# A change to a kernel

A Trainium2 kernel in raw Bass. Each change is traced through the code before it is run; then its result is given, and at the end why.

## The inputs

The reference program's inputs, by name, type and shape:

~~~text
x: float32 [16, 256, 512]
ctx_2048: float32 [16, 256, 512]
g_xattn: float32 [1]
g_ffn: float32 [1]
L0_xattn_time_decay: float32 [512]
L0_xattn_time_first: float32 [512]
L0_ffn_W1: float32 [2048, 512]
L0_ffn_W2: float32 [512, 2048]
L0_ffn_W3: float32 [2048, 512]
~~~

## The kernel

This version passes the check below.

~~~python
from contextlib import ExitStack
import numpy as np
import concourse.bass as bass
from concourse import mybir
F32 = mybir.dt.float32
F16 = mybir.dt.float16
BF16 = mybir.dt.bfloat16
I32 = mybir.dt.int32
ALU = mybir.AluOpType
ACT = mybir.ActivationFunctionType
P = 128
B, T, D, H = 16, 256, 512, 2048
TOK = 512
NB = TOK // T
CHUNKS = B * T // TOK
RUNS = CHUNKS + 1
KT = D // P
SLOTS = H // P
LAG = 2
HBUF = 4
EPS = 1e-5
F16_MAX = 65504.0
RSQRT_MAGIC = float(0x5F3759DF)
NEWTON = 3
LN_STEPS = 2 + 3 * NEWTON
WP = 4
PW = H // WP
FLYS = (3, 2, 2, 3)
STAT_STEP = [(0, 1), (2, 0), (11, 1), (13, 0)]
FRONT1_END = 11
SPLIT_SLOT = {1: 6, 2: 7, 4: 8, 6: 9, 8: 10, 10: 11}
LO_ON_VECTOR = (2, 3, 4, 5, 7, 9, 11)
def flamingo_block(nc, x_in, v_in, tdf_in, gx_in, gf_in, w1_in, w3_in, w2_in, had_in, out):
    with ExitStack() as ctx:
        def sb(name, shape, dt):
            return ctx.enter_context(nc.sbuf_tensor(name, shape, dt))
        def ps(name, shape):
            return ctx.enter_context(nc.psum_tensor(name, shape, F32))
        def sem(name):
            return ctx.enter_context(nc.semaphore(name))
        w1h, w1l = sb("w1h", [P, WP, KT, PW], F16), sb("w1l", [P, WP, KT, PW], BF16)
        w3h, w3l = sb("w3h", [P, WP, KT, PW], F16), sb("w3l", [P, WP, KT, PW], BF16)
        w2h, w2l = sb("w2h", [P, KT, SLOTS, P], F16), sb("w2l", [P, KT, SLOTS, P], BF16)
        xin = sb("xin", [P, KT, TOK], F32)
        v = sb("v", [P, KT, TOK], F32)
        x1 = sb("x1", [P, 2, KT, TOK], F32)
        xc = sb("xc", [P, KT, TOK], F32)
        ea = sb("ea", [P, KT, TOK], F32)
        eb = sb("eb", [P, KT, TOK], F32)
        bv = sb("bv", [P, KT, TOK], F32)
        psum2 = sb("psum2", [P, 2, TOK], F32)
        var_eps = sb("var_eps", [P, TOK], F32)
        rstd = sb("rstd", [P, TOK], F32)
        newton_tmp = sb("newton_tmp", [P, TOK], F32)
        xn = sb("xn", [P, 2, KT * TOK], F32)
        xnh = [xn[:, par, 0:KT * TOK // 2].bitcast(F16).rearrange("p (k n) -> p k n", k=KT)
               for par in range(2)]
        xnl = [xn[:, par, KT * TOK // 2:].bitcast(BF16).rearrange("p (k n) -> p k n", k=KT)
               for par in range(2)]
        work = sb("work", [P, 9 * TOK], F32)
        th = work[:, 0:2 * TOK].rearrange("p (b n) -> p b n", b=2)
        hf = work[:, 2 * TOK:4 * TOK].rearrange("p (b n) -> p b n", b=2)
        hh = work[:, 4 * TOK:6 * TOK].bitcast(F16).rearrange("p (b n) -> p b n", b=HBUF)
        hl = work[:, 6 * TOK:8 * TOK].bitcast(BF16).rearrange("p (b n) -> p b n", b=HBUF)
        ug = work[:, 8 * TOK:9 * TOK]
        had = sb("hadamard", [P, 2, P], F32)
        ones = sb("ones", [P, P], F32)
        cc = sb("cc", [P, 6, KT], F32)
        td, tf, exp_td, decay, bias_a, bias_b = (cc[:, i, :] for i in range(6))
        gt = sb("gt", [P, 4], F32)
        def last_pieces(w):
            return w[:, WP // 2:, :, :].rearrange("p a k n -> p (a k n)").bitcast(F32)
        raw = [x1[:, 1, :, :].rearrange("p k n -> p (k n)"), xn[:, 1, :],
               work[:, 0:4 * TOK], work[:, 4 * TOK:8 * TOK]]
        fw = [(last_pieces(w3h), last_pieces(w3l)), (last_pieces(w1h), last_pieces(w1l))]
        po = ps("po", [P, KT, TOK])
        pg = ps("pg", [P, TOK])
        pl = ps("pl", [P, TOK])
        pst = ps("pst", [P, 2, TOK])
        x_half, v_half = ([sem(f"{name}_half{h}") for h in range(2)] for name in "xv")
        x_loaded, v_loaded = sem("x_loaded"), sem("v_loaded")
        const_loaded, had_loaded = sem("const_loaded"), sem("had_loaded")
        raw_loaded = [sem(f"raw_loaded{i}") for i in range(4)]
        out_stored = [sem("out_stored0"), sem("out_stored1")]
        ones_set, biases = sem("ones_set"), sem("biases")
        cst_exp, cst_tanh, cst_decay = sem("cst_exp"), sem("cst_tanh"), sem("cst_decay")
        had_mm = sem("had_mm")
        had_read = sem("had_read")
        fly_add, fly_sub = sem("fly_add"), sem("fly_sub")
        raw_hi, raw_clamped = sem("raw_hi"), sem("raw_clamped")
        raw_lo_vector, raw_lo_pool = sem("raw_lo_vector"), sem("raw_lo_pool")
        pair_sum, chan_sum = sem("pair_sum"), sem("chan_sum")
        stat = sem("stat")
        centred, squared, normed = sem("centred"), sem("squared"), sem("normed")
        newton = sem("newton")
        exp_a, exp_b = sem("exp_a"), sem("exp_b")
        weighed = sem("weighed")
        scan_b, scan_a = sem("scan_b"), sem("scan_a")
        num_done, den_done = sem("num_done"), sem("den_done")
        rec_done, y_done, x1_done = sem("rec_done"), sem("y_done"), sem("x1_done")
        xn_hi, xn_lo = sem("xn_hi"), sem("xn_lo")
        gate, lin, down = sem("gate"), sem("lin"), sem("down")
        tanhed, gated, hidden = sem("tanhed"), sem("gated"), sem("hidden")
        hid_hi, hid_lo = sem("hid_hi"), sem("hid_lo")
        final = sem("final")
        down_tail, tail_stored = sem("down_tail"), sem("tail_stored")
        def wait(eng, s, count):
            if not isinstance(count, int) or count > 0:
                eng.wait_ge(s, count)
        class Run:
            def __init__(self, r, par=0, turn=0):
                self.r, self.par, self.turn = r, par, turn
                self.half = isinstance(r, int) and r < 2
                self.cols = slice(r * T, r * T + T) if self.half else slice(0, TOK)
                self.n = T if self.half else TOK
                self.batches = (r,) if self.half else range(NB)
            def previous(self):
                return Run(0) if self.half else Run(self.r - 1, 1 - self.par)
            def tile(self, j):
                return self.r * SLOTS + (j + 1)
            def downs(self, j):
                if self.half and self.r == 0:
                    return j + 1
                return self.r * SLOTS + (j + 1 - LAG)
            def nth(self, k, of):
                return self.r * of + (k + 1)
        def run_loop(eng, body, last=RUNS - 1):
            with eng.Fori(0, (last - 2) // 2) as i:
                for k in range(2):
                    body(Run(i * 2 + (2 + k), 1 - k, i))
        def front_steps(run, j):
            if not run.half:
                ahead = Run(run.r + 1, 1 - run.par, run.turn)
                return [(ahead, j)]
            at, start, end = run.r * SLOTS + j, FRONT1_END + 1, 2 * SLOTS - 1
            return ([(Run(1), e) for e in range(SLOTS) if e * FRONT1_END // (SLOTS - 1) == at] +
                    [(Run(2, 1), e) for e in range(SLOTS)
                     if start + e * (end - start) // (SLOTS - 1) == at])
        pieces = [("w1", 0), ("w3", 0)] + [("w2", q) for q in range(KT)]
        pieces += [(w, p) for p in range(1, WP) for w in ("w1", "w3")]
        W2_0, LATE = 2, 2 + KT
        place = [2, 3] + [0, 1] * (len(pieces) // 2 - 1)
        loads = [place[:n + 1].count(place[n]) for n in range(len(pieces))]
        parts = {"w1": (w1h, w1l), "w3": (w3h, w3l), "w2": (w2h, w2l)}
        def wait_split(eng, n):
            on_vector = sum(m < n for m in LO_ON_VECTOR)
            wait(eng, raw_lo_vector, on_vector)
            wait(eng, raw_lo_pool, n - on_vector)
        def hi_of(n):
            return parts[pieces[n][0]][0][:, pieces[n][1], :, :].rearrange("p a b -> p (a b)")
        def lo_of(n):
            return parts[pieces[n][0]][1][:, pieces[n][1], :, :].rearrange("p a b -> p (a b)")
        def split_source(n):
            q = n - W2_0
            return fw[q % 2][FLYS[q] % 2] if pieces[n][0] == "w2" else raw[place[n]]
        def weights_lo(eng, n, done):
            eng.wait_ge(raw_clamped, n + 1)
            eng.tensor_tensor(lo_of(n), split_source(n), hi_of(n), ALU.subtract).then_inc(done, 1)
        def butterfly(eng, q, stage, op, half, done):
            if stage == 0:
                eng.wait_ge(had_read, KT * q + KT)
                if q >= 2:
                    wait_split(eng, W2_0 + q - 1)
            else:
                eng.wait_ge(fly_add, sum(FLYS[:q]) + stage)
                eng.wait_ge(fly_sub, sum(FLYS[:q]) + stage)
            src, dst = (fw[q % 2][(stage + i) % 2] for i in range(2))
            inner = P << (FLYS[q] - 1 - stage)
            a = src.rearrange("p (o h i) -> p o h i", h=2, i=inner)
            b = dst.rearrange("p (o h i) -> p o h i", h=2, i=inner)
            eng.tensor_tensor(b[:, :, half, :], a[:, :, 0, :], a[:, :, 1, :], op).then_inc(done, 1)
        block = ctx.enter_context(nc.Block())
        @block.sync
        def _(sp):
            raw_in = {"w1": w1_in, "w3": w3_in, "w2": w2_in}
            def load_weights(n):
                if W2_0 + 2 <= n < LATE + 2:
                    sp.wait_ge(had_mm, KT * (n - W2_0 - 1))
                elif n >= LATE + 2:
                    wait_split(sp, n - 1)
                w, p = pieces[n]
                sp.dma_start(raw[place[n]], raw_in[w][p]).then_inc(raw_loaded[place[n]], 16)
            def load_half(dst, src, half, loaded):
                cols = slice(half * T, half * T + T)
                sp.dma_start(dst[:, :, cols], src[0][:, :, cols]).then_inc(loaded[half], 16)
            def load(c):
                sp.wait_ge(x1_done, c * KT + KT)
                sp.dma_start(xin[:, :, :], x_in[c]).then_inc(x_loaded, 16)
                sp.wait_ge(num_done, c * KT + KT)
                sp.dma_start(v[:, :, :], v_in[c]).then_inc(v_loaded, 16)
            def store(c, par):
                sp.wait_ge(final, c * KT + KT)
                sp.dma_start(out[c], x1[:, par, :, :]).then_inc(out_stored[par], 16)
            def steady(run):
                store(run.r - 2, 1 - run.par)
                load(run.r + 1)
            load_half(xin, x_in, 0, x_half)
            load_weights(0)
            sp.dma_start(cc[:, 0:2, :], tdf_in).then_inc(const_loaded, 16)
            sp.dma_start(gt[:, 0:1], gx_in.partition_broadcast(P)).then_inc(const_loaded, 16)
            sp.dma_start(gt[:, 1:2], gf_in.partition_broadcast(P)).then_inc(const_loaded, 16)
            sp.dma_start(had[:, :, :], had_in).then_inc(had_loaded, 16)
            load_weights(W2_0)
            load_weights(1)
            load_half(v, v_in, 0, v_half)
            load_weights(W2_0 + 1)
            load_half(xin, x_in, 1, x_half)
            load_half(v, v_in, 1, v_half)
            for n in range(W2_0 + 2, LATE):
                load_weights(n)
            for n in range(LATE, len(pieces)):
                load_weights(n)
            load(1)
            load(2)
            run_loop(sp, steady, last=RUNS - 3)
            steady(Run(RUNS - 3, 1))
            store(CHUNKS - 3, 1)
            store(CHUNKS - 2, 0)
            for d in range(KT):
                sp.wait_ge(final, CHUNKS * KT - KT + d + 1)
                sp.dma_start(out[CHUNKS - 1][:, d, :], x1[:, 1, d, :]).then_inc(tail_stored, 16)
            sp.wait_ge(out_stored[0], 16 * (CHUNKS // 2))
            sp.wait_ge(out_stored[1], 16 * (CHUNKS // 2 - 1))
            sp.wait_ge(tail_stored, 16 * KT)
        @block.tensor
        def _(pe):
            def statistic(run, k):
                bank = pst[:, k % 2, run.cols]
                if run.half:
                    if k == 0:
                        pe.wait_ge(x_half[run.r], 16)
                    elif k == 2:
                        pe.wait_ge(x1_done, run.nth(KT - 1, KT))
                    else:
                        pe.wait_ge(squared, run.nth(k // 2, 2))
                    src = (xin, eb, x1[:, 0, :, :], eb)[k][:, :, run.cols]
                    for t in range(KT):
                        mm = pe.matmul(bank, ones[:, :], src[:, t, :], start=(t == 0),
                                       stop=(t == KT - 1))
                    mm.then_inc(stat, 1)
                else:
                    pe.wait_ge(chan_sum, run.nth(k, 4) - 8)
                    if k % 2 == 0:
                        pe.wait_ge(centred, run.nth(k // 2, 2) - 1)
                    pe.matmul(bank, ones[:, :], psum2[:, 0, :], start=True, stop=True).then_inc(stat, 1)
            def hadamard(q, g):
                bits = KT - 1 if FLYS[q] == 2 else KT // 2
                n = W2_0 + q
                pe.wait_ge(raw_loaded[place[n]], 16 * loads[n])
                if True:
                    wait(pe, had_read, KT * (q - 1) + g + 1)
                    sources = [s for s in range(KT) if (s ^ g) & ~bits == 0]
                    for s in sources:
                        negated = bin(g & s & bits).count("1") % 2
                        mm = pe.matmul(po[:, g, :], had[:, negated, :],
                                       raw[place[n]][:, s * TOK:(s + 1) * TOK],
                                       start=(s == sources[0]), stop=(s == sources[-1]))
                    mm.then_inc(had_mm, 1)
            def up(run, j, wh, wl, bank, freed, done):
                wait(pe, freed, run.tile(j - 1))
                piece, col = j // (PW // P), j % (PW // P) * P
                for k in range(KT):
                    hi, lo = wh[:, piece, k, col:col + P], wl[:, piece, k, col:col + P]
                    nh, nl = xnh[run.par][:, k, run.cols], xnl[run.par][:, k, run.cols]
                    pe.matmul(bank[:, 0:run.n], hi, nh, start=(k == 0), stop=False)
                    pe.matmul(bank[:, 0:run.n], hi, nl, start=False, stop=False)
                    mm = pe.matmul(bank[:, 0:run.n], lo, nh, start=False, stop=(k == KT - 1))
                mm.then_inc(done, 1)
            def down_tile(run, j, d):
                b, first = j % HBUF, j == 0 and not (run.half and run.r == 1)
                acc, h, l = po[:, d, run.cols], hh[:, b, run.cols], hl[:, b, run.cols]
                pe.matmul(acc, w2h[:, d, j, :], h, start=first, stop=False, skip_group_check=True)
                pe.matmul(acc, w2h[:, d, j, :], l, start=False, stop=False, skip_group_check=True)
                return pe.matmul(acc, w2l[:, d, j, :], h, start=False, stop=(j == SLOTS - 1),
                                 skip_group_check=True)
            def down_product(run, j):
                pe.wait_ge(hid_hi, run.tile(j))
                pe.wait_ge(hid_lo, run.tile(j))
                for d in range(KT):
                    if j == 0 and not run.half:
                        pe.wait_ge(final, run.nth(d, KT) - 2 * KT)
                    mm = down_tile(run, j, d)
                mm.then_inc(down, 1)
            def ffn(run, front=True):
                pe.wait_ge(xn_hi, run.nth(0, 1))
                pe.wait_ge(xn_lo, run.nth(0, 1))
                for j in range(SLOTS):
                    steps = front_steps(run, j) if front else []
                    if run.half and run.r == 0:
                        if j % (PW // P) == 0:
                            wait_split(pe, LATE + 2 * (j * P // PW) if j else W2_0)
                        if j == LAG:
                            wait_split(pe, LATE)
                    up(run, j, w1h, w1l, pg, gated, gate)
                    for ahead, step in steps:
                        if (step, 0) in STAT_STEP:
                            statistic(ahead, STAT_STEP.index((step, 0)))
                    up(run, j, w3h, w3l, pl, hidden, lin)
                    for ahead, step in steps:
                        if (step, 1) in STAT_STEP:
                            statistic(ahead, STAT_STEP.index((step, 1)))
                    if j >= LAG:
                        down_product(run, j - LAG)
                    elif not run.half:
                        down_product(run.previous(), SLOTS - LAG + j)
            pe.wait_ge(ones_set, 1)
            statistic(Run(0), 0)
            statistic(Run(0), 1)
            pe.wait_ge(had_loaded, 16)
            for q in range(2):
                for g in range(KT):
                    hadamard(q, g)
            hadamard(2, 0)
            statistic(Run(0), 2)
            hadamard(2, 1)
            statistic(Run(0), 3)
            hadamard(2, 2)
            hadamard(2, 3)
            for g in range(KT):
                hadamard(3, g)
            ffn(Run(0))
            ffn(Run(1))
            run_loop(pe, ffn)
            last = Run(RUNS - 1, 1)
            ffn(last, front=False)
            for d in range(KT):
                for j in range(SLOTS - LAG, SLOTS):
                    pe.wait_ge(hid_hi, last.tile(j))
                    pe.wait_ge(hid_lo, last.tile(j))
                    mm = down_tile(last, j, d)
                mm.then_inc(down_tail, 1)
        @block.scalar
        def _(act):
            def squares(run, k):
                act.wait_ge(centred, run.nth(k, 2))
                act.activation(eb[:, :, run.cols], xc[:, :, run.cols], ACT.Square).then_inc(squared, 1)
            def exps(run, e, bias, done):
                act.wait_ge(normed, run.nth(0, 2))
                for k in range(KT):
                    act.activation(e[:, k, run.cols], xc[:, k, run.cols], ACT.Exp,
                                   bias=bias[:, k:k + 1]).then_inc(done, 1)
            def norm_hi(run):
                act.wait_ge(normed, run.nth(1, 2))
                if not run.half:
                    act.wait_ge(lin, run.tile(-1) - SLOTS)
                act.copy(xnh[run.par][:, :, run.cols], xc[:, :, run.cols]).then_inc(xn_hi, 1)
            def tanh(run, j):
                act.wait_ge(gate, run.tile(j))
                wait(act, gated, run.tile(j - 2))
                act.activation(th[:, j % 2, 0:run.n], pg[:, 0:run.n], ACT.Tanh,
                               scale=0.5).then_inc(tanhed, 1)
            def weights_hi(n):
                if pieces[n][0] == "w2":
                    flown = sum(FLYS[:n - W2_0 + 1])
                    act.wait_ge(fly_add, flown)
                    act.wait_ge(fly_sub, flown)
                else:
                    act.wait_ge(raw_loaded[place[n]], 16 * loads[n])
                if n == LATE + 2:
                    wait_split(act, LATE)
                act.copy(hi_of(n), split_source(n)).then_inc(raw_hi, 1)
            def read_hadamard(q):
                if q >= 2:
                    act.wait_ge(fly_add, sum(FLYS[:q - 1]))
                    act.wait_ge(fly_sub, sum(FLYS[:q - 1]))
                    if FLYS[q - 2] % 2 == 0:
                        wait_split(act, W2_0 + q - 1)
                for g in range(KT):
                    act.wait_ge(had_mm, KT * q + g + 1)
                    act.mul(fw[q % 2][0][:, g * TOK:(g + 1) * TOK], po[:, g, :],
                            float(0.5 / np.sqrt(H))).then_inc(had_read, 1)
            def front_step(run, step):
                if step == 0:
                    squares(run, 0)
                elif step == 3:
                    exps(run, ea, bias_a, exp_a)
                    exps(run, eb, bias_b, exp_b)
                elif step == 11:
                    squares(run, 1)
                elif step == 14:
                    norm_hi(run)
            def ffn(run, front=True):
                for j in range(SLOTS):
                    tanh(run, j)
                    if run.half and run.r == 0:
                        if j == 0:
                            weights_hi(LATE - 1)
                        if j in SPLIT_SLOT:
                            weights_hi(SPLIT_SLOT[j])
                    for ahead, step in front_steps(run, j) if front else []:
                        front_step(ahead, step)
            act.wait_ge(const_loaded, 48)
            act.activation(exp_td, td, ACT.Exp).then_inc(cst_exp, 1)
            act.activation(gt[:, 2:4], gt[:, 0:2], ACT.Tanh).then_inc(cst_tanh, 1)
            act.wait_ge(cst_exp, 1)
            act.activation(decay, exp_td, ACT.Exp, scale=-1.0).then_inc(cst_decay, 1)
            act.wait_ge(biases, 2)
            weights_hi(0)
            squares(Run(0), 0)
            weights_hi(1)
            read_hadamard(0)
            exps(Run(0), eb, bias_b, exp_b)
            exps(Run(0), ea, bias_a, exp_a)
            read_hadamard(1)
            squares(Run(0), 1)
            weights_hi(2)
            read_hadamard(2)
            norm_hi(Run(0))
            weights_hi(3)
            weights_hi(4)
            read_hadamard(3)
            ffn(Run(0))
            ffn(Run(1))
            run_loop(act, ffn)
            ffn(Run(RUNS - 1, 1), front=False)
        @block.vector
        def _(dve):
            def centre(run, k):
                dve.wait_ge(stat, run.nth(2 * k, 4))
                if k == 0:
                    wait(dve, xn_hi, run.r)
                    wait(dve, xn_lo, run.r)
                else:
                    dve.wait_ge(x1_done, run.nth(KT - 1, KT))
                src = (xin if k == 0 else x1[:, run.par, :, :])[:, :, run.cols]
                mean = pst[:, 0:1, run.cols].to_broadcast([P, KT, run.n])
                dve.tensor_tensor(xc[:, :, run.cols], src, mean, ALU.subtract).then_inc(centred, 1)
            def rsqrt(run, k):
                base = run.r * (2 * LN_STEPS)
                at = k * LN_STEPS
                ve, rs, nt = (buf[:, 0:run.n] for buf in (var_eps, rstd, newton_tmp))
                dve.wait_ge(stat, run.nth(2 * k + 1, 4))
                dve.tensor_scalar(ve, pst[:, 1, run.cols], EPS, None, ALU.add).then_inc(newton, 1)
                dve.wait_ge(newton, base + (at + 1))
                dve.tensor_scalar(rs.bitcast(I32), ve.bitcast(I32), -0.5, RSQRT_MAGIC,
                                  ALU.mult, ALU.add).then_inc(newton, 1)
                for s in range(NEWTON):
                    step = at + 2 + 3 * s
                    dve.wait_ge(newton, base + step)
                    dve.tensor_tensor(nt, rs, rs, ALU.mult).then_inc(newton, 1)
                    dve.wait_ge(newton, base + (step + 1))
                    dve.scalar_tensor_tensor(out=nt, in0=nt, scalar=-0.5, in1=ve,
                                             op0=ALU.mult, op1=ALU.mult).then_inc(newton, 1)
                    dve.wait_ge(newton, base + (step + 2))
                    dve.scalar_tensor_tensor(out=rs, in0=nt, scalar=1.5, in1=rs,
                                             op0=ALU.add, op1=ALU.mult).then_inc(newton, 1)
            def normalise(run, k):
                dve.wait_ge(newton, run.nth(k, 2) * LN_STEPS)
                dve.wait_ge(squared, run.nth(k, 2))
                scale = rstd[:, 0:run.n].unsqueeze(1).to_broadcast([P, KT, run.n])
                dve.tensor_tensor(xc[:, :, run.cols], xc[:, :, run.cols], scale,
                                  ALU.mult).then_inc(normed, 1)
            def weigh(run):
                if run.half:
                    dve.wait_ge(v_half[run.r], 16)
                else:
                    dve.wait_ge(v_loaded, run.r * 16 - 16)
                cols = run.cols
                dve.wait_ge(exp_b, run.nth(KT - 1, KT))
                dve.tensor_tensor(bv[:, :, cols], eb[:, :, cols], v[:, :, cols],
                                  ALU.mult).then_inc(weighed, 1)
                dve.wait_ge(exp_a, run.nth(KT - 1, KT))
                dve.tensor_tensor(v[:, :, cols], ea[:, :, cols], v[:, :, cols],
                                  ALU.mult).then_inc(weighed, 1)
            def scan(run, buf, done):
                dve.wait_ge(weighed, run.nth(1, 2))
                for k in range(KT):
                    for b in run.batches:
                        seq = buf[:, k, b * T:(b + 1) * T]
                        last = dve.tensor_tensor_scan(seq, decay[:, k:k + 1].to_broadcast([P, T]), seq,
                                                      0.0, ALU.mult, ALU.add)
                    last.then_inc(done, 1)
            def reciprocal(run, k):
                dve.wait_ge(den_done, run.nth(k, KT))
                dve.reciprocal(eb[:, k, run.cols], eb[:, k, run.cols]).then_inc(rec_done, 1)
            def residual(run, k):
                dve.wait_ge(y_done, run.nth(k, KT))
                if k == 0 and not run.half:
                    wait_split(dve, len(pieces))
                dve.scalar_tensor_tensor(out=x1[:, run.par, k, run.cols], in0=bv[:, k, run.cols],
                                         scalar=gt[:, 2:3], in1=xin[:, k, run.cols], op0=ALU.mult,
                                         op1=ALU.add).then_inc(x1_done, 1)
            def norm_lo(run):
                dve.wait_ge(xn_hi, run.nth(0, 1))
                dve.tensor_tensor(xnl[run.par][:, :, run.cols], xc[:, :, run.cols],
                                  xnh[run.par][:, :, run.cols], ALU.subtract).then_inc(xn_lo, 1)
            def gate_times(run, j):
                wait(dve, hidden, run.tile(j - 1))
                dve.wait_ge(tanhed, run.tile(j))
                dve.scalar_tensor_tensor(out=ug[:, 0:run.n], in0=th[:, j % 2, 0:run.n], scalar=1.0,
                                         in1=pg[:, 0:run.n], op0=ALU.add,
                                         op1=ALU.mult).then_inc(gated, 1)
            def times_lin(run, j):
                dve.wait_ge(lin, run.tile(j))
                dve.wait_ge(gated, run.tile(j))
                wait(dve, hid_lo, run.tile(j - 2))
                dve.tensor_tensor(hf[:, j % 2, run.cols], ug[:, 0:run.n], pl[:, 0:run.n],
                                  ALU.mult).then_inc(hidden, 1)
            def hidden_hi(run, j):
                if not run.half or j >= HBUF:
                    dve.wait_ge(down, run.downs(j - HBUF))
                dve.wait_ge(hidden, run.tile(j))
                dve.tensor_scalar(hh[:, j % HBUF, run.cols], hf[:, j % 2, run.cols], F16_MAX, -F16_MAX,
                                  ALU.min, ALU.max).then_inc(hid_hi, 1)
            def finish(c, par, d, done, count):
                dve.wait_ge(done, count)
                dve.scalar_tensor_tensor(out=x1[:, par, d, :], in0=po[:, d, :], scalar=gt[:, 3:4],
                                         in1=x1[:, par, d, :], op0=ALU.mult,
                                         op1=ALU.add).then_inc(final, 1)
            def clamp(n):
                dve.wait_ge(raw_hi, n + 1)
                dve.tensor_scalar(hi_of(n), hi_of(n), F16_MAX, -F16_MAX, ALU.min,
                                  ALU.max).then_inc(raw_clamped, 1)
            def sums(q, stage):
                butterfly(dve, q, stage, ALU.add, 0, fly_add)
            def front_step_early(run, step):
                if step == 3:
                    normalise(run, 0)
                if 7 <= step <= 10:
                    reciprocal(run, step - 7)
                if step == 14:
                    normalise(run, 1)
            def front_step_late(run, step):
                if step == 0:
                    centre(run, 0)
                elif step == 2:
                    rsqrt(run, 0)
                elif step == 4:
                    weigh(run)
                elif step == 5:
                    scan(run, ea, scan_b)
                elif step == 6:
                    scan(run, v, scan_a)
                    if not isinstance(run.r, int):
                        dve.wait_ge(out_stored[run.par], run.turn * 16 + 16)
                elif 7 <= step <= 10:
                    residual(run, step - 7)
                elif step == 11:
                    centre(run, 1)
                elif step == 13:
                    rsqrt(run, 1)
                elif step == 14:
                    norm_lo(run)
            def ffn(run, front=True):
                for j in range(SLOTS):
                    steps = front_steps(run, j) if front else []
                    if j == LAG and not run.half:
                        for d in range(KT):
                            finish(run.r - 2, 1 - run.par, d, down, run.downs(-1))
                    gate_times(run, j)
                    if j > 0:
                        hidden_hi(run, j - 1)
                    elif not run.half or run.r > 0:
                        hidden_hi(run.previous(), SLOTS - 1)
                    if run.half and run.r == 0 and j in SPLIT_SLOT:
                        clamp(SPLIT_SLOT[j])
                    for ahead, step in steps[:1]:
                        front_step_early(ahead, step)
                    times_lin(run, j)
                    if run.half and run.r == 0 and j == 0:
                        for stage in range(FLYS[-1]):
                            sums(KT - 1, stage)
                        clamp(LATE - 1)
                        weights_lo(dve, LATE - 1, raw_lo_vector)
                    for ahead, step in steps[:1]:
                        front_step_late(ahead, step)
                    for ahead, step in steps[1:]:
                        front_step_early(ahead, step)
                        front_step_late(ahead, step)
                    if run.half and run.r == 0 and SPLIT_SLOT.get(j) in LO_ON_VECTOR:
                        weights_lo(dve, SPLIT_SLOT[j], raw_lo_vector)
            dve.memset(ones[:, :], 1.0 / D).then_inc(ones_set, 1)
            dve.wait_ge(const_loaded, 48)
            dve.tensor_scalar(bias_a, tf, -1.0, 0.0, ALU.mult, ALU.min).then_inc(biases, 1)
            dve.tensor_scalar(bias_b, tf, 0.0, None, ALU.min).then_inc(biases, 1)
            dve.wait_ge(cst_tanh, 1)
            dve.wait_ge(cst_decay, 1)
            a = Run(0)
            centre(a, 0)
            clamp(0)
            rsqrt(a, 0)
            normalise(a, 0)
            clamp(1)
            sums(0, 0)
            weigh(a)
            scan(a, ea, scan_b)
            scan(a, v, scan_a)
            for k in range(KT):
                reciprocal(a, k)
            sums(0, 1)
            for k in range(KT):
                residual(a, k)
            sums(0, 2)
            centre(a, 1)
            sums(1, 0)
            sums(1, 1)
            rsqrt(a, 1)
            normalise(a, 1)
            clamp(2)
            norm_lo(a)
            weights_lo(dve, 2, raw_lo_vector)
            sums(2, 0)
            clamp(3)
            weights_lo(dve, 3, raw_lo_vector)
            sums(2, 1)
            clamp(4)
            weights_lo(dve, 4, raw_lo_vector)
            ffn(a)
            ffn(Run(1))
            run_loop(dve, ffn)
            last = Run(RUNS - 1, 1)
            ffn(last, front=False)
            hidden_hi(last, SLOTS - 1)
            for d in range(KT):
                finish(CHUNKS - 1, 1, d, down_tail, d + 1)
        @block.gpsimd
        def _(pool):
            def channel_sum(run, k):
                if k == 0:
                    pool.wait_ge(x_loaded, run.r * 16 - 16)
                elif k == 2:
                    pool.wait_ge(x1_done, run.nth(KT - 1, KT))
                else:
                    pool.wait_ge(squared, run.nth(k // 2, 2))
                pool.wait_ge(stat, run.nth(k, 4) - 1)
                src = (xin[:, :, :], eb[:, :, :], x1[:, run.par, :, :], eb[:, :, :])[k]
                pool.tensor_tensor(psum2[:, :, :], src[:, 0:2, :], src[:, 2:4, :],
                                   ALU.add).then_inc(pair_sum, 1)
                pool.wait_ge(pair_sum, run.nth(k, 4) - 8)
                pool.tensor_tensor(psum2[:, 0, :], psum2[:, 0, :], psum2[:, 1, :],
                                   ALU.add).then_inc(chan_sum, 1)
            def add_state(run, k, term, state, scanned, done):
                pool.wait_ge(scanned, run.nth(k, KT))
                t = term[:, k, run.cols].rearrange("p (b t) -> p b t", t=T)
                s = state[:, k, run.cols].rearrange("p (b t) -> p b t", t=T)
                pool.tensor_tensor(t[:, :, 1:T], t[:, :, 1:T], s[:, :, 0:T - 1], ALU.add)
                pool.tensor_tensor(t[:, :, 0:1], t[:, :, 0:1], s[:, :, 0:1],
                                   ALU.add).then_inc(done, 1)
            def quotient(run, k):
                pool.wait_ge(rec_done, run.nth(k, KT))
                pool.wait_ge(num_done, run.nth(k, KT))
                pool.tensor_tensor(bv[:, k, run.cols], bv[:, k, run.cols], eb[:, k, run.cols],
                                   ALU.mult).then_inc(y_done, 1)
            def hidden_lo(run, j):
                if not run.half or j >= HBUF:
                    pool.wait_ge(down, run.downs(j - HBUF))
                pool.wait_ge(hid_hi, run.tile(j))
                pool.tensor_tensor(hl[:, j % HBUF, run.cols], hf[:, j % 2, run.cols],
                                   hh[:, j % HBUF, run.cols], ALU.subtract).then_inc(hid_lo, 1)
            def differences(q, stage):
                butterfly(pool, q, stage, ALU.subtract, 1, fly_sub)
            def front_step(run, step):
                if step == 0 and not run.half:
                    channel_sum(run, 0)
                elif step == 1 and not run.half:
                    channel_sum(run, 1)
                elif step == 6:
                    for k in range(KT):
                        add_state(run, k, eb, ea, scan_b, den_done)
                elif step == 7:
                    for k in range(KT):
                        add_state(run, k, bv, v, scan_a, num_done)
                    quotient(run, 0)
                elif 8 <= step <= 10:
                    quotient(run, step - 7)
                    if step == 10 and not run.half:
                        channel_sum(run, 2)
                elif step == 12 and not run.half:
                    channel_sum(run, 3)
            def ffn(run, front=True):
                for j in range(SLOTS):
                    if run.half and run.r == 0 and j == 0:
                        for stage in range(FLYS[-1]):
                            differences(KT - 1, stage)
                    for ahead, step in front_steps(run, j) if front else []:
                        front_step(ahead, step)
                    if run.half and run.r == 0 and j in SPLIT_SLOT and SPLIT_SLOT[j] not in LO_ON_VECTOR:
                        weights_lo(pool, SPLIT_SLOT[j], raw_lo_pool)
                    if j > 0:
                        hidden_lo(run, j - 1)
                    elif not run.half or run.r > 0:
                        hidden_lo(run.previous(), SLOTS - 1)
            a = Run(0)
            weights_lo(pool, 0, raw_lo_pool)
            weights_lo(pool, 1, raw_lo_pool)
            differences(0, 0)
            for k in range(KT):
                add_state(a, k, eb, ea, scan_b, den_done)
            for k in range(KT):
                add_state(a, k, bv, v, scan_a, num_done)
            for k in range(KT):
                quotient(a, k)
            differences(0, 1)
            differences(0, 2)
            for q in range(1, KT - 1):
                for stage in range(FLYS[q]):
                    differences(q, stage)
            ffn(a)
            ffn(Run(1))
            run_loop(pool, ffn)
            last = Run(RUNS - 1, 1)
            ffn(last, front=False)
            hidden_lo(last, SLOTS - 1)
def kernel(x, ctx_2048, g_xattn, g_ffn, L0_xattn_time_decay, L0_xattn_time_first,
           L0_ffn_W1, L0_ffn_W2, L0_ffn_W3):
    import concourse.bacc as bacc
    from concourse.bass_utils import run_bass_kernel_spmd
    def chunked(a):
        return np.ascontiguousarray(
            np.asarray(a).reshape(CHUNKS, TOK, KT, P).transpose(0, 3, 2, 1))
    def up_layout(w):
        return np.ascontiguousarray(
            np.asarray(w).reshape(WP, PW, KT, P).transpose(0, 3, 2, 1).reshape(WP, P, KT * PW))
    w2 = np.asarray(L0_ffn_W2).reshape(KT, P, SLOTS, P).transpose(0, 3, 2, 1).reshape(KT, P, SLOTS * P)
    per_channel = np.stack([np.asarray(L0_xattn_time_decay).reshape(KT, P).T,
                            np.asarray(L0_xattn_time_first).reshape(KT, P).T], axis=1)
    had = np.ones((1, 1), np.float32)
    while had.shape[0] < P:
        had = np.block([[had, had], [had, -had]])
    arrays = {
        "x_t": chunked(x), "ctx_t": chunked(ctx_2048), "tdf": np.ascontiguousarray(per_channel),
        "gx": np.asarray(g_xattn), "gf": np.asarray(g_ffn),
        "w1_t": up_layout(L0_ffn_W1), "w3_t": up_layout(L0_ffn_W3), "w2_t": np.ascontiguousarray(w2),
        "had_in": np.ascontiguousarray(np.stack([had, -had], axis=1)),
    }
    nc = bacc.Bacc("TRN2", target_bir_lowering=False, num_devices=1)
    args = [nc.dram_tensor(name, a.shape, F32, kind="ExternalInput").ap() for name, a in arrays.items()]
    out = nc.dram_tensor("out_t", (CHUNKS, P, KT, TOK), F32, kind="ExternalOutput").ap()
    flamingo_block(nc, *args, out)
    got = run_bass_kernel_spmd(nc, [arrays], core_ids=[0]).results[0]["out_t"]
    return np.asarray(got).transpose(0, 3, 2, 1).reshape(B, T, D)
~~~

## The check

Each version is built for the chip and then run in the instruction-level simulator with its race detector on. The run must end, and the outputs must be finite and agree with the reference within bounds. A version can fail by a data race, a semaphore race, a deadlock, NaN or inf, wrong values, a read of memory that it has not written, or a refusal by the build. The simulator fills memory that was never written with NaN and refuses most reads of bytes that still belong to an earlier tile. The race detector takes semaphore waits and drains, with what follows from them, as order. Queue order serves between TensorE's matmuls and transposes, except in the row-tile case below; on another engine it does not order a compute instruction's write after an earlier compute instruction's read, whatever the distance. It also counts as data races, when nothing orders them, two engines on one PSUM bank and 32-partition quadrant, reads included; two matmuls from different row tiles of one tiling mode into one bank and quadrant; and two Pool instructions in which different Q7 cores both read or both write the same 16 partitions, the cores being counted from each operand's start partition. A wait on an engine's compute instruction covers its earlier compute instructions. Most reads of SBUF or PSUM bytes last written under another tensor's name are refused, padding included.

## Change 1, to the kernel above

~~~diff
--- before.py
+++ after.py
@@ -116,6 +116,8 @@
                 self.batches = (r,) if self.half else range(NB)
             def previous(self):
                 return Run(0) if self.half else Run(self.r - 1, 1 - self.par)
+            def bank_cols(self, j):
+                return slice(j % 2 * T, j % 2 * T + T) if self.half else slice(0, TOK)
             def tile(self, j):
                 return self.r * SLOTS + (j + 1)
             def downs(self, j):
@@ -257,14 +259,15 @@
                                        start=(s == sources[0]), stop=(s == sources[-1]))
                     mm.then_inc(had_mm, 1)
             def up(run, j, wh, wl, bank, freed, done):
-                wait(pe, freed, run.tile(j - 1))
+                cols = run.bank_cols(j)
+                wait(pe, freed, run.tile(j - 2 if run.half else j - 1))
                 piece, col = j // (PW // P), j % (PW // P) * P
                 for k in range(KT):
                     hi, lo = wh[:, piece, k, col:col + P], wl[:, piece, k, col:col + P]
                     nh, nl = xnh[run.par][:, k, run.cols], xnl[run.par][:, k, run.cols]
-                    pe.matmul(bank[:, 0:run.n], hi, nh, start=(k == 0), stop=False)
-                    pe.matmul(bank[:, 0:run.n], hi, nl, start=False, stop=False)
-                    mm = pe.matmul(bank[:, 0:run.n], lo, nh, start=False, stop=(k == KT - 1))
+                    pe.matmul(bank[:, cols], hi, nh, start=(k == 0), stop=False)
+                    pe.matmul(bank[:, cols], hi, nl, start=False, stop=False)
+                    mm = pe.matmul(bank[:, cols], lo, nh, start=False, stop=(k == KT - 1))
                 mm.then_inc(done, 1)
             def down_tile(run, j, d):
                 b, first = j % HBUF, j == 0 and not (run.half and run.r == 1)
@@ -347,7 +350,7 @@
             def tanh(run, j):
                 act.wait_ge(gate, run.tile(j))
                 wait(act, gated, run.tile(j - 2))
-                act.activation(th[:, j % 2, 0:run.n], pg[:, 0:run.n], ACT.Tanh,
+                act.activation(th[:, j % 2, 0:run.n], pg[:, run.bank_cols(j)], ACT.Tanh,
                                scale=0.5).then_inc(tanhed, 1)
             def weights_hi(n):
                 if pieces[n][0] == "w2":
@@ -488,13 +491,13 @@
                 wait(dve, hidden, run.tile(j - 1))
                 dve.wait_ge(tanhed, run.tile(j))
                 dve.scalar_tensor_tensor(out=ug[:, 0:run.n], in0=th[:, j % 2, 0:run.n], scalar=1.0,
-                                         in1=pg[:, 0:run.n], op0=ALU.add,
+                                         in1=pg[:, run.bank_cols(j)], op0=ALU.add,
                                          op1=ALU.mult).then_inc(gated, 1)
             def times_lin(run, j):
                 dve.wait_ge(lin, run.tile(j))
                 dve.wait_ge(gated, run.tile(j))
                 wait(dve, hid_lo, run.tile(j - 2))
-                dve.tensor_tensor(hf[:, j % 2, run.cols], ug[:, 0:run.n], pl[:, 0:run.n],
+                dve.tensor_tensor(hf[:, j % 2, run.cols], ug[:, 0:run.n], pl[:, run.bank_cols(j)],
                                   ALU.mult).then_inc(hidden, 1)
             def hidden_hi(run, j):
                 if not run.half or j >= HBUF:
~~~

### Trace

1. The hunks, in order.
- `Run.bank_cols(j)`: a new helper. It gives columns 0:256 or 256:512 by the parity of `j` for half runs (r = 0, 1), and 0:512 for full runs.
- `up`: the wait on `freed` (`gated` for `pg`, `hidden` for `pl`) goes from `run.tile(j - 1)` to `run.tile(j - 2)` for half runs. The matmul outputs go to `bank[:, cols]`.
- `tanh`: ScalarE reads `pg[:, run.bank_cols(j)]`.
- `gate_times`: VectorE reads `pg[:, run.bank_cols(j)]`.
- `times_lin`: VectorE reads `pl[:, run.bank_cols(j)]`.
No SBUF tensor, PSUM tensor or semaphore is added.

2. Shapes and legality. `T` = 256 and `TOK` = 512, so `slice(j % 2 * T, j % 2 * T + T)` is 0:256 or 256:512, in range for `pg` and `pl`, which are `[P, TOK]`. The outputs are 256 fp32 columns, 1 KiB, matching the moving operand `xnh[...][:, k, run.cols]` of 256 columns. The `tanh` output `th[:, j % 2, 0:run.n]` is also 256 wide, and so are `ug` and `hf[..., run.cols]`. VectorE reads one PSUM tensor in each of the two changed instructions, the other input being in SBUF. Legality closes on these shapes. For full runs the slice is 0:512, the same as `0:run.n`, and `tile(j - 1)` is kept, so runs 2 onwards are unaltered in themselves.

3. Bank geometry. `pg` is 512 fp32 per partition, 2 KiB, which is one bank; `pl` is another. PSUM as used is `po` 4 banks, `pg` 1, `pl` 1, `pst` 2, which makes 8. Both halves of `pg` therefore lie in one bank, and every tile covers all 128 partitions, so all four quadrants. The alternation by `j` separates bytes, not banks.

4. Does `start=(k == 0)` in one half harm the other? Per the Trainium skill's PSUM page, `first_mm` clears `has_written` bits over the whole bank and quadrants written, but no data. At `up(j)` the group of `up(j - 1)` in the other half has already had its last matmul (`k == KT - 1`) issued earlier on the same PE queue, and matmuls complete in program order. No later matmul accumulates into that old half without its own start. The sums stay right; this closes on the order of the `for k` loops.

5. Are the bytes of a half reused too early? In Run(0), j = 2 writes columns 0:256, last read for tile 0. The wait is `gated >= tile(0)` = 1, met by `gate_times(0)`, the VectorE read of tile 0. `gate_times(0)` waits `tanhed >= 1`, so the ScalarE read of tile 0 is covered too. For `pl`, `hidden >= 1` covers `times_lin(0)`. At Run(1), j = 0: `tile(-2)` = 16 - 1 = 15, covering tile 14 of Run(0), which used half 0. At Run(2), j = 0, `tile(-1)` = 32 covers everything. By bytes alone the scheme is consistent. The remaining question is the bank.

6. Can TensorE write `pg` while ScalarE reads it? Run(0), by hand:
- j = 0: `up(run, 0, w1h, w1l, pg, gated, gate)` has `tile(-2)` = -1, so `wait` emits nothing. It writes `pg` 0:256 and brings `gate` to 1. Then `statistic(Run(1), 0)` may run from `front_steps`; it waits on `x_half[1]`. `up` for `pl` follows with `hidden` count -1, again no wait. `j >= LAG` is false and the run is half, so no `down_product`.
- j = 1: `tile(-1)` = 0, so `wait` with count 0 emits nothing. The matmuls write `pg` 256:512 at once after tile 0's work.
ScalarE meanwhile does `act.wait_ge(gate, 1)` and reads `pg` 0:256 in `tanh(run, 0)`; VectorE later reads the same columns in `gate_times(run, 0)` after `tanhed >= 1`.

7. Does anything else put `up(1)` behind those reads? The waits that TensorE passes between the two `pg` groups are `x_half[1]` and the skipped `hidden` wait. Neither depends on `tanh(0)` or `gate_times(0)`. The `wait_split(pe, ...)` guards concern `raw_lo_vector` and `raw_lo_pool`; at j = 1 none is emitted, since `1 % (PW // P)` with `PW // P` = 4 is not 0 and j is not `LAG`. The earlier one at j = 0 comes before `gate` is raised. So nothing orders the j = 1 writes of `pg` with the ScalarE read of tile 0 or the VectorE read of tile 0. The old count `tile(0)` = 1 on `gated` did that.

8. The same bank, all quadrants, two engines: the Trainium skill's PSUM page says a TensorE write together with a ScalarE or VectorE read on one bank and quadrant raises `PSUM_COLLISION`, including when the two touch disjoint columns. The check counts it as a data race. This is followed to the failure.

9. A middle trip, Run(0), j = 6. `up` waits `gated >= tile(4)` = 5, so tile 4 is read out, while tile 5 need not be. Earlier on PE, `down_product(run, 3)` at j = 5 waits `hid_hi` and `hid_lo` >= 4, which does not reach tile 5. Tile 5's `tanh` and `gate_times` remain unordered with tile 6's matmuls. The last trip, j = 15, waits for 14, and tile 14 (count 15) is likewise left open. Run(1) repeats this, its first trip included, with 15 instead of 16.

10. The `pl` bank. At Run(0), j = 1, the `hidden` wait has count 0 and is skipped. `times_lin(run, 0)` on VectorE waits `lin >= 1` and reads `pl` 0:256 while TensorE may write `pl` 256:512. So the same conflict arises on the second bank.

11. ScalarE against VectorE. `tanh(run, 1)` waits `gate >= 2` and a `gated` count of 0, skipped. Formerly `gate >= 2` implied `gated >= 1` through PE's wait. Now `tanh(1)` can read `pg` 256:512 while `gate_times(0)` reads 0:256, one bank, two engines. Reads against reads are counted, so this is a third unordered pair.

12. Could a hang or another fault come first? Every changed wait has a lower count than before, on semaphores whose increments are unaltered, so no new cycle arises. `th[:, j % 2, ...]` is still guarded by `wait(act, gated, run.tile(j - 2))`, and `ug` by `wait(dve, hidden, run.tile(j - 1))`. `gated` and `hidden` are incremented by VectorE alone, so no wait becomes ambiguous. All columns read are written by their own tile's matmuls before `gate` or `lin` reaches the tile's count.

13. Weighing. Byte reuse, accumulation bits and shapes close. The bank conflict does not: TensorE's tile 1 write of `pg` against the ScalarE and VectorE reads of tile 0 lacks any ordering wait, from the second trip of the first run. The `pl` pair and the ScalarE/VectorE read pair follow. The forecast is a data race by PSUM bank conflict, in Run(0) at j = 1.

Verdict before the run: it fails with a data race (chance of passing: 3 in 100).

### Result

The version failed with a data race.

~~~text
PsumBankConflict: PSUM bank conflict (core 0): Activation READ(pg) and the earlier PE WRITE(pg) both use PSUM bank 4, partitions 0-31, and nothing orders them: the earlier instruction is PE instruction #104 and engine Activation is only synchronized with PE instructions through #76.
Prior Instruction I-315 :  PE Matmult out=[dt.float32@pg_set+256:[[512, 128], [1, 256]]] in=[dt.float16@xn_set+1536:[[8192, 128], [1, 256]], dt.bfloat16@w1l_set+1664:[[8192, 128], [1, 128]]] start_tensor_calc=False stop_tensor_calc=True tile_size=(128, 128) tile_position=(0, 0)  update:S[gate]++1
Current Instruction I-3736 : ACT Activation wait:S[gate]>=1 out=[dt.float32@work_set:[[4608, 128], [1, 256]]] in=[dt.float32@pg_set:[[512, 128], [1, 256]], 0, 0.5, 0] func=ActivationFunctionType.Tanh  update:S[tanhed]++1
~~~

## Trying a fix

Step 7 found this fault, with step 8 for the bank rule: the "earlier PE WRITE(pg)", #104 at `pg_set+256`, is tile 1; ScalarE's `tanh` of tile 0 waits only `S[gate]>=1`, synchronized through #76. Steps 10 and 11 name the same slip on `pl` and between readers.

~~~diff
--- before.py
+++ after.py
@@ -117,6 +117,8 @@
             def previous(self):
                 return Run(0) if self.half else Run(self.r - 1, 1 - self.par)
-            def bank_cols(self, j):
-                return slice(j % 2 * T, j % 2 * T + T) if self.half else slice(0, TOK)
+            def bank(self, j, part):
+                if self.half:
+                    return (pg, pl)[j % 2][:, part * T:part * T + T]
+                return (pg, pl)[part][:, 0:TOK]
             def tile(self, j):
                 return self.r * SLOTS + (j + 1)
@@ -260,5 +262,4 @@
                     mm.then_inc(had_mm, 1)
             def up(run, j, wh, wl, bank, freed, done):
-                cols = run.bank_cols(j)
                 wait(pe, freed, run.tile(j - 2 if run.half else j - 1))
                 piece, col = j // (PW // P), j % (PW // P) * P
@@ -266,7 +267,7 @@
                     hi, lo = wh[:, piece, k, col:col + P], wl[:, piece, k, col:col + P]
                     nh, nl = xnh[run.par][:, k, run.cols], xnl[run.par][:, k, run.cols]
-                    pe.matmul(bank[:, cols], hi, nh, start=(k == 0), stop=False)
-                    pe.matmul(bank[:, cols], hi, nl, start=False, stop=False)
-                    mm = pe.matmul(bank[:, cols], lo, nh, start=False, stop=(k == KT - 1))
+                    pe.matmul(bank, hi, nh, start=(k == 0), stop=False)
+                    pe.matmul(bank, hi, nl, start=False, stop=False)
+                    mm = pe.matmul(bank, lo, nh, start=False, stop=(k == KT - 1))
                 mm.then_inc(done, 1)
             def down_tile(run, j, d):
@@ -295,9 +296,9 @@
                         if j == LAG:
                             wait_split(pe, LATE)
-                    up(run, j, w1h, w1l, pg, gated, gate)
+                    up(run, j, w1h, w1l, run.bank(j, 0), hidden if run.half else gated, gate)
                     for ahead, step in steps:
                         if (step, 0) in STAT_STEP:
                             statistic(ahead, STAT_STEP.index((step, 0)))
-                    up(run, j, w3h, w3l, pl, hidden, lin)
+                    up(run, j, w3h, w3l, run.bank(j, 1), hidden, lin)
                     for ahead, step in steps:
                         if (step, 1) in STAT_STEP:
@@ -349,7 +350,7 @@
                 act.copy(xnh[run.par][:, :, run.cols], xc[:, :, run.cols]).then_inc(xn_hi, 1)
             def tanh(run, j):
-                act.wait_ge(gate, run.tile(j))
+                act.wait_ge(lin if run.half else gate, run.tile(j))
                 wait(act, gated, run.tile(j - 2))
-                act.activation(th[:, j % 2, 0:run.n], pg[:, run.bank_cols(j)], ACT.Tanh,
+                act.activation(th[:, j % 2, 0:run.n], run.bank(j, 0), ACT.Tanh,
                                scale=0.5).then_inc(tanhed, 1)
             def weights_hi(n):
@@ -492,5 +493,5 @@
                 dve.wait_ge(tanhed, run.tile(j))
                 dve.scalar_tensor_tensor(out=ug[:, 0:run.n], in0=th[:, j % 2, 0:run.n], scalar=1.0,
-                                         in1=pg[:, run.bank_cols(j)], op0=ALU.add,
+                                         in1=run.bank(j, 0), op0=ALU.add,
                                          op1=ALU.mult).then_inc(gated, 1)
             def times_lin(run, j):
@@ -498,5 +499,5 @@
                 dve.wait_ge(gated, run.tile(j))
                 wait(dve, hid_lo, run.tile(j - 2))
-                dve.tensor_tensor(hf[:, j % 2, run.cols], ug[:, 0:run.n], pl[:, run.bank_cols(j)],
+                dve.tensor_tensor(hf[:, j % 2, run.cols], ug[:, 0:run.n], run.bank(j, 1),
                                   ALU.mult).then_inc(hidden, 1)
             def hidden_hi(run, j):
~~~

Half runs now alternate whole banks: a tile's gate and linear products share one bank. `tanh` waits for `lin`, and the bank's next writer waits for `hidden` of tile j - 2, which covers all three reads. At Run(2), `gated` >= 32 follows `hidden` of tile 14, and `pl` waits for 32. The new risk is a cycle through `lin`, but the statistics between the products need only earlier trips. PSUM stays at eight banks, so a pass is likely. Chance of passing: 90 in 100.

The patched version passed the check.

The run confirms that the bank conflicts are gone with no cycle through `lin`; the patched version was not run on a chip. The patch cures the fault: in half runs TensorE may still write the next tile while ScalarE and VectorE read the last, now in the other bank. It gives up the overlap of `tanh` with its own tile's linear product. No run tested a single hunk alone, so none is proven by itself.

## Why change 1 failed

Two engines that access one PSUM bank and quadrant with nothing to order them conflict even at disjoint columns: the rule comes from the check and the Trainium skill's PSUM page. Before the change `wait(pe, freed, run.tile(j - 1))` kept them apart, since `gate_times` itself waits for `tanhed`.

A chip is harmed too when the accesses overlap: that page reports `PSUM_COLLISION` and wrong data read. The overlap itself is not run.

The trace in hindsight. The trace's forecast was right; steps 7 and 8 decided it.

Step 6 says of the statistic that "`up` for `pl` follows". `STAT_STEP` holds `(0, 1)`, so it runs after that `up`.

Step 10, "TensorE may write `pl` 256:512" at j = 1, is false. `statistic(Run(1), 1)` first waits `squared` >= 3, which needs `centred` >= 3, issued after `times_lin(run, 0)`. The `pl` conflict is likely from j = 2.

Step 11, "`tanh(1)` can read `pg` 256:512 while `gate_times(0)` reads", is false. `weights_hi(LATE - 1)` before it waits `fly_add` >= 10, raised after `times_lin(run, 0)`. The pair is likely from `tanh(2)` with `gate_times(1)`.

In the patched version neighbouring half-run tiles use different banks, and the wait on `hidden` guards each bank's reuse, so neither pair remains. The failing run's message settles only the `pg` write against `tanh(0)`.

To carry over. When a change puts two engines on different columns of one PSUM bank and loosens a wait between them, check order by bank and quadrant, reads against reads included, not by bytes alone. Before naming a further pair, follow the waits in between on both engines.
